# A change to a kernel

A Trainium2 kernel in raw Bass. Each change is traced through the code before it is run; then its result is given, and at the end why.

## The inputs

From the reference program:

~~~python
kernel_name = 'mk_adaln_d2_jaxref_r8_97a993'
~~~

The reference program's inputs, by name, type and shape:

~~~text
L0_attn_seq: float32 [2, 1024, 128]
L0_attn_g_norm: float32 [128]
L0_attn_W_qkv: float32 [128, 3072]
L0_attn_W_out: float32 [1024, 128]
L0_attn_pm: float32 [2, 16, 16, 64]
L0_ffn_gate_w: float32 [64, 128]
L0_ffn_gate_bias: float32 [64]
L0_ffn_Wg: float32 [64, 88, 128]
L0_ffn_Wu: float32 [64, 88, 128]
L0_ffn_Wd: float32 [64, 128, 88]
L0_ffn_Sg: float32 [176, 128]
L0_ffn_Su: float32 [176, 128]
L0_ffn_Sd: float32 [128, 176]
L0_c: float32 [2, 128]
L0_wmod: float32 [128, 768]
L1_attn_norm_w: float32 [128]
L1_attn_op_w: float32 [128, 128]
L1_attn_op_b: float32 [128]
L1_attn_f_in_w: float32 [514, 64]
L1_attn_f_conv_w: float32 [384, 4]
L1_attn_f_conv_b: float32 [384]
L1_attn_f_dt_bias: float32 [2]
L1_attn_f_A_log: float32 [2]
L1_attn_f_D: float32 [2]
L1_attn_f_gnorm_w: float32 [128]
L1_attn_f_outp_w: float32 [64, 128]
L1_attn_b_in_w: float32 [514, 64]
L1_attn_b_conv_w: float32 [384, 4]
L1_attn_b_conv_b: float32 [384]
L1_attn_b_dt_bias: float32 [2]
L1_attn_b_A_log: float32 [2]
L1_attn_b_D: float32 [2]
L1_attn_b_gnorm_w: float32 [128]
L1_attn_b_outp_w: float32 [64, 128]
L1_ffn_w_router: float32 [128, 16]
L1_ffn_b_router: float32 [16]
L1_ffn_w1: float32 [512, 128]
L1_ffn_b1: float32 [512]
L1_ffn_w2: float32 [128, 512]
L1_ffn_b2: float32 [128]
L1_c: float32 [2, 128]
L1_wmod: float32 [128, 768]
~~~

## The kernel

This version passes the check below. Parts that the changes do not touch are left out, as marked.

~~~python
from contextlib import ExitStack
import numpy as np
import concourse.bass as bass
from concourse import mybir
F32 = mybir.dt.float32
F32R = mybir.dt.float32r
BF16 = mybir.dt.bfloat16
ALU = mybir.AluOpType
ACT = mybir.ActivationFunctionType
AX = mybir.AxisListType
P = 128
BATCH, SEQ = 2, 1024
TOK = BATCH * SEQ
TILES = TOK // P
BLK = 512
BLKS = TOK // BLK
HEADS, DH, SEG, PM = 16, 64, 64, 16
PAIRS = HEADS // 2
KEYS = SEG + PM
ITER = 256
# ... lines 21 to 28 left out
CONVPAD = 6
# ... lines 30 to 34 left out
def alloc(nc, ctx):
    def sb(name, shape, dt=F32):
        return ctx.enter_context(nc.sbuf_tensor(name, shape, dt))
    def ps(name, shape, dt=F32):
        return ctx.enter_context(nc.psum_tensor(name, shape, dt))
    def sem(name):
        return ctx.enter_context(nc.semaphore(name))
    return sb, ps, sem
def stage_modulation(nc, d, g):
    with ExitStack() as ctx:
        sb, ps, sem = alloc(nc, ctx)
        ct = sb("ct", [P, 2, BATCH])
        st = sb("st", [P, 2, BATCH])
        wmod = sb("wmod", [P, 2, 6 * P])
        mag = sb("mag", [P, 2, 2, BATCH])
        sgn = sb("sgn", [P, 2, 2, BATCH])
        mp = ps("mp", [P, 2, 6, BATCH])
        s_c, s_x, s_silu, s_mod, s_dve = sem("m_c"), sem("m_x"), sem("m_silu"), sem("m_mod"), sem("m_dve")
        block = ctx.enter_context(nc.Block())
        @block.sync
        def _(sp):
            sp.dma_start(ct[:, :, :], d["ct"]).then_inc(s_c, 16)
            sp.dma_start(wmod[:, :, :], d["wmod"]).then_inc(s_c, 16)
            sp.dma_start(g.X[:, :], d["xT"]).then_inc(s_x, 16)
# ... lines 59 to 69 left out
        def _(pe):
            pe.wait_ge(s_silu, 1)
            for layer in range(2):
                for v in range(6):
                    mm = nc.tensor.matmul(mp[:, layer, v, :], wmod[:, layer, v * P:(v + 1) * P],
                                          st[:, layer, :], start=True, stop=True)
            mm.then_inc(s_mod, 1)
        @block.vector
        def _(dve):
# ... lines 79 to 85 left out
            for n, v in enumerate((1, 4)):
                nc.vector.tensor_scalar(g.mod[:, :, v, :], g.mod[:, :, v, :], 1.0, None, ALU.add).then_inc(s_dve, 1)
# ... lines 88 to 92 left out
            nc.vector.tensor_scalar(sgn[:, :, :, :], sgn[:, :, :, :], -1.0, None, ALU.add).then_inc(s_dve, 1)
            dve.wait_ge(s_dve, 11)
            nc.vector.tensor_scalar(mag[:, :, :, :], mag[:, :, :, :], 0.25, None, ALU.max).then_inc(s_dve, 1)
            dve.wait_ge(s_dve, 12)
            nc.vector.tensor_tensor(gates, mag[:, :, :, :], sgn[:, :, :, :], ALU.mult).then_inc(s_dve, 1)
def stage_norm(nc, g, tag, layer, half, rms=None, residual=None, loads=(), splits=()):
    norms = 2 if rms else 1
    scale, shift = (1, 0) if half == 0 else (4, 3)
    with ExitStack() as ctx:
        sb, ps, sem = alloc(nc, ctx)
        D, XN, SQ = (sb(tag + n, [P, TOK]) for n in ("D", "XN", "SQ"))
        ST, R = sb(tag + "ST", [P, norms, TILES]), sb(tag + "R", [P, norms, TILES])
        RH, RL = (sb(tag + n, [P, norms, TILES], F32R) for n in ("RH", "RL"))
# ... lines 106 to 119 stand in the diff
        def cols(b):
            return slice(b * BLK, (b + 1) * BLK)
        @block.sync
        def _(sp):
            for dst, src in loads:
                sp.dma_start(dst, src).then_inc(s_load, 16)
            if loads:
                sp.wait_ge(s_load, 16 * len(loads))
        @block.tensor
        def _(pe):
            def mean_square(n, b):
                i = ORDER.index((n, b))
                pe.wait_ge(s_sq, i + 1)
                if i >= 2:
                    pe.wait_ge(s_root, i - 1)
                for t in range(TB):
                    at = slice(b * BLK + t * P, b * BLK + (t + 1) * P)
                    mm = nc.tensor.matmul(ms_ps[:, i % 2, t:t + 1], SQ[:, at], g.mean_col[:, :], start=True, stop=True)
# ... lines 138 to 154 stand in the diff
                if b >= 2:
                    broadcast(0, b - 2)
            for i in range(3, len(ORDER)):
                mean_square(*ORDER[i])
                broadcast(*ORDER[i - 1])
            broadcast(*ORDER[-1])
        @block.scalar
        def _(act):
            nc.scalar.preload_act_table(ACT.Sqrt)
            def root(n, b):
                i = ORDER.index((n, b))
                act.wait_ge(s_ms, i + 1)
                nc.scalar.activation(ST[:, n, TB * b:TB * (b + 1)], ms_ps[:, i % 2, 0:TB], ACT.Sqrt,
# ... lines 168 to 174 stand in the diff
            done = 0
            for i, (n, b) in enumerate(ORDER):
                if n == 0:
                    act.wait_ge(s_cent, b + 1)
                    nc.scalar.activation(SQ[:, cols(b)], d_ps[:, b % 2, :], ACT.Square).then_inc(s_sq, 1)
                else:
                    modulate(b)
                    done += 1
                    act.wait_ge(s_h, b + 1)
                    act.wait_ge(s_ms, ORDER.index((0, b)) + 1)
                    nc.scalar.activation(SQ[:, cols(b)], g.H[:, cols(b)], ACT.Square).then_inc(s_sq, 1)
                if i >= 1:
                    root(*ORDER[i - 1])
                if 4 <= i < 4 + len(splits):
                    if i == 4:
                        act.wait_ge(s_load, 16 * len(loads))
                    raw, high, _ = splits[i - 4]
                    nc.scalar.activation(high, raw, ACT.Copy).then_inc(s_high, 1)
            root(*ORDER[-1])
            for b in range(done, BLKS):
                modulate(b)
        @block.gpsimd
        def _(pool):
            for i, (n, b) in enumerate(ORDER):
                pool.wait_ge(s_inv, 4 * i + 3)
                if i >= 2:
                    pool.wait_ge(s_r, i - 1)
# ... lines 202 to 206 left out
        def _(dve):
            def inverse(n, b):
                i, tiles = ORDER.index((n, b)), slice(TB * b, TB * (b + 1))
                dve.wait_ge(s_root, i + 1)
                nc.vector.reciprocal(R[:, n, tiles], ST[:, n, tiles]).then_inc(s_inv, 1)
                dve.wait_ge(s_inv, 4 * i + 1)
                nc.vector.tensor_copy(RH[:, n, tiles], R[:, n, tiles]).then_inc(s_inv, 1)
                dve.wait_ge(s_inv, 4 * i + 2)
                nc.vector.tensor_tensor(RL[:, n, tiles], R[:, n, tiles], RH[:, n, tiles], ALU.subtract).then_inc(s_inv, 1)
                if i >= 2:
                    dve.wait_ge(s_r, i - 1)
                nc.vector.tensor_tensor(DH[:, i % 2, :].rearrange("p (t k) -> p t k", t=TB),
                                        g.ident[:, :].unsqueeze(1).broadcast_to([P, TB, P]),
                                        RH[:, n, tiles].unsqueeze(2).broadcast_to([P, TB, P]), ALU.mult).then_inc(s_inv, 1)
            def apply(n, b):
# ... lines 222 to 233 stand in the diff
                        for c in range(BLKS):
# ... lines 235 to 241 stand in the diff
                    inverse(*ORDER[i - 1])
                if i >= 2:
                    apply(*ORDER[i - 2])
                if 5 <= i < 5 + len(splits):
                    raw, high, low = splits[i - 5]
                    dve.wait_ge(s_high, i - 4)
                    nc.vector.tensor_tensor(low, raw, high, ALU.subtract)
            inverse(*ORDER[-1])
            for n, b in ORDER[-2:]:
                apply(n, b)
NEIGHBOUR = [i ^ 1 for i in range(32)]
def attention_loads(d, g, sb):
# ... lines 254 to 261 left out
    loads = [(g.Y[:, :], d["wqk"]), (a.wv[:, :], d["wv"]), (a.wo[:, :, :], d["wo"]),
             (a.pmk[:, :, :], d["pmk"]), (a.maskb[:, :], d["maskb"]), (a.identb[:, :], d["identb"])]
    for par in range(2):
        for seg in range(SEGS):
            loads.append((a.V[SEG:KEYS, par, seg, :], d["pmv"]))
    wqk = g.Y[:, :].rearrange("p (a b) -> p a b", b=P)
    halves = [slice(0, PAIRS), slice(PAIRS, 2 * PAIRS)]
    splits = [(a.wv[:, :], a.wvh[:, :], a.wvl[:, :])] + [(wqk[:, h, :], a.wqkh[:, h, :], a.wqkl[:, h, :]) for h in halves]
    return a, loads, splits
def stage_attention(nc, d, g, a):
    with ExitStack() as ctx:
        sb, ps, sem = alloc(nc, ctx)
# ... lines 274 to 276 left out
        T = sb("T", [P, 2, 2, ITER])
        S = sb("S", [P, 2, 2, ITER])
# ... lines 279 to 283 left out
        PR = sb("PR", [P, 4, QG, KEYS])
        PT = sb("PT", [KEYS, 4, QG, P])
        OT = sb("OT", [P, 2, PAIRS, ITER])
# ... lines 287 to 291 left out
        s_pm, s_gh, s_gl, s_cs = (sem("a_" + n) for n in ("pm", "gh", "gl", "cs"))
        s_qk, s_rot, s_sin, s_add = (sem("a_" + n) for n in ("qk", "rot", "sin", "add"))
        s_v, s_vev = sem("a_v"), sem("a_vev")
        s_sc, s_mx, s_nm, s_exp, s_sum, s_rc, s_pr = (sem("a_" + n) for n in ("sc", "mx", "nm", "exp", "sum", "rc", "pr"))
        s_tr, s_ptev, s_av, s_oev, s_y, s_yev = (sem("a_" + n) for n in ("tr", "ptev", "av", "oev", "y", "yev"))
# ... lines 297 to 311 left out
        def _(sp):
            def load(n, par):
                src = d["cs"][bass.ds(n, 1), :, :].rearrange("o p n -> (o p) n")
# ... lines 315 to 324 left out
        def _(pe):
            def scores(it, par, u):
# ... lines 327 to 332 left out
                for j in range(QG):
                    for s in range(2):
                        mm = nc.tensor.matmul(
# ... lines 336 to 339 left out
                mm.then_inc(s_sc, 1)
            def transposes(U, u):
# ... lines 342 to 344 left out
                for j in range(QG):
                    mm = nc.tensor.transpose(pt_bank[0:KEYS, u % 2, j, :], PR[:, u % 4, j, :], g.ident[:, :])
                mm.then_inc(s_tr, 1)
            def values(U, u, it, par):
# ... lines 349 to 354 left out
                for j in range(QG):
                    for s in range(2):
                        for odd in range(2):
                            head = 2 * (QG * hh + j) + odd
                            mm = nc.tensor.matmul(o_bank[DH * odd:DH * (odd + 1), j, SEG * s:SEG * (s + 1)],
                                                  V[:, par, 2 * sp_ + s, head * DH:(head + 1) * DH],
                                                  PT[:, (u - 1 + odd) % 4, j, SEG * s:SEG * (s + 1)], start=True, stop=True)
                mm.then_inc(s_av, 1)
            def project_qk(n, par, i):
                if not (isinstance(n, int) and n == 0 and i < 2):
                    pe.wait_ge(s_rot, 2 * (n * ROPES + i - 1))
                for h in range(2):
# ... lines 367 to 369 left out
                    mm = nc.tensor.matmul(out, wqkl[:, c, :], Gh[:, par, :], start=False, stop=True)
                mm.then_inc(s_qk, 1)
# ... lines 372 to 378 left out
            def project_out(it, par, vdone):
                pe.wait_ge(s_oev, (it + 1) * (UNITS // 2))
                pe.wait_ge(s_vev, vdone)
                for hp in range(PAIRS):
                    mm = nc.tensor.matmul(v_bank[:, 0:ITER], wo[:, hp, :], OT[:, par, hp, :],
                                          start=(hp == 0), stop=(hp == PAIRS - 1))
                mm.then_inc(s_y, 1)
# ... lines 386 to 426 left out
        def _(dve):
            def low_block(n, par):
# ... lines 429 to 431 left out
                nc.vector.tensor_tensor(Gl[:, par, :], g.U[:, bass.ds(n * ITER, ITER)], Gh[:, par, :], ALU.subtract).then_inc(s_gl, 1)
# ... lines 433 to 442 left out
            def softmax_a(it, u):
# ... lines 444 to 446 left out
                nc.vector.tensor_reduce(MX[:, u % 2, :], S, AX.X, ALU.max).then_inc(s_mx, 1)
# ... lines 448 to 451 left out
            def softmax_b(it, u):
                U = it * UNITS + u
                dve.wait_ge(s_exp, U + 1)
                nc.vector.tensor_reduce(SM[:, u % 2, :], PR[:, u % 4, :, :], AX.X, ALU.add).then_inc(s_sum, 1)
# ... lines 456 to 481 left out
        def _(pool):
# ... lines 483 to 489 left out
            def add(n, par, i):
# ... lines 491 to 494 left out
                if i % 4 < 2:
                    nc.gpsimd.tensor_tensor(Q[:, par, two, :], T[:, i % 2, :, :], S[:, i % 2, :, :], ALU.add).then_inc(s_add, 1)
                else:
                    nc.gpsimd.tensor_tensor(K[:, par, two, :, 0:SEG], T[:, i % 2, :, :].rearrange("p h (s k) -> p h s k", s=SEGS),
                                            S[:, i % 2, :, :].rearrange("p h (s k) -> p h s k", s=SEGS), ALU.add).then_inc(s_add, 1)
# ... lines 500 to 512 left out
        def _(act):
# ... lines 514 to 523 left out
            def take_pt(U, u, it):
# ... lines 525 to 527 left out
                nc.scalar.activation(PT[:, u % 4, :, :], pt_bank[0:KEYS, u % 2, :, :], ACT.Copy).then_inc(s_ptev, 1)
            def take_v(n, par, v):
# ... lines 530 to 532 left out
                for s in range(2):
                    nc.scalar.activation(V[0:SEG, par, 2 * (v // 2) + s, 512 * (v % 2):512 * (v % 2 + 1)],
                                         v_bank[SEG * s:SEG * (s + 1), :], ACT.Copy).then_inc(s_vev, 1)
            def take_o(U, u, it, par):
# ... lines 537 to 539 left out
                nc.scalar.activation(OT[:, par, QG * hh:QG * (hh + 1), P * sp_:P * (sp_ + 1)], o_bank[:, :, :],
                                     ACT.Copy).then_inc(s_oev, 1)
            def take_y(it):
                act.wait_ge(s_y, it + 3)
                nc.scalar.activation(g.Y[:, bass.ds(it * ITER, ITER)], v_bank[:, 0:ITER], ACT.Copy).then_inc(s_yev, 1)
            def high_block(n, par):
                if not (isinstance(n, int) and n < 2):
                    act.wait_ge(s_v, (n - 1) * (VH // 2))
                nc.scalar.activation(Gh[:, par, :], g.U[:, bass.ds(n * ITER, ITER)], ACT.Copy).then_inc(s_gh, 1)
# ... lines 549 to 579 left out
def stage_route(nc, d, g, r, e):
    with ExitStack() as ctx:
        sb, ps, sem = alloc(nc, ctx)
# ... lines 583 to 591 left out
        SP = sb("SP", [P, TILES, 2, EXPERTS])
        lg = ps("lg", [P, 2, TILES // 2, EXPERTS])
        rt = ps("rt", [P, 2, 4, P])
        s_lg, s_sig, s_v, s_tr, s_ev, s_hh = (sem("r_" + n) for n in ("lg", "sig", "v", "tr", "ev", "hh"))
# ... lines 596 to 601 left out
        def _(pe):
            for t in range(TILES):
                mm = nc.tensor.matmul(lg[:, t // 8, t % 8, :], g.H[:, t * P:(t + 1) * P], gate[:, :], start=True, stop=True)
                if t % 8 == 7:
                    mm.then_inc(s_lg, 1)
            pe.wait_ge(s_v, ROUTE_STEPS)
            for q in range(TILES // 4):
                if q >= 2:
                    pe.wait_ge(s_ev, q - 1)
                for t in range(4):
                    mm = nc.tensor.transpose(rt[:, q % 2, t, :], SP[:, 4 * q + t, :, :], g.ident[:, :])
                mm.then_inc(s_tr, 1)
        @block.gpsimd
        def _(pool):
# ... lines 616 to 619 left out
            for n in range(AHEAD):
                pool.wait_ge(e.s_wh, n + 1)
                nc.gpsimd.tensor_tensor(e.WL[:, n, :, :], e.W[:, n, 0:3, :], e.WH[:, n, 0:3, :], ALU.subtract).then_inc(e.s_wl, 1)
        @block.scalar
        def _(act):
# ... lines 625 to 628 left out
            for b in range(BLKS):
                cols = slice(b * BLK, (b + 1) * BLK)
                nc.scalar.activation(g.Hh[:, cols], g.H[:, cols], ACT.Copy).then_inc(s_hh, 1)
            for n in range(AHEAD):
                act.wait_ge(e.s_ld[n], 16)
                nc.scalar.activation(e.WH[:, n, :, :], e.W[:, n, :, :], ACT.Copy).then_inc(e.s_wh, 1)
            for q in range(TILES // 4):
                act.wait_ge(s_tr, q + 1)
                nc.scalar.activation(g.RT[:, q * BLK:(q + 1) * BLK].rearrange("p (t k) -> p t k", t=4),
                                     rt[:, q % 2, :, :], ACT.Copy).then_inc(s_ev, 1)
        @block.vector
        def _(dve):
# ... lines 641 to 659 left out
            step(nc.vector.tensor_reduce(per_group(CNT), grouped(EQ), AX.X, ALU.add))
            step(nc.vector.scalar_tensor_tensor(out=LOW[:, :, :], in0=EQ[:, :, :], scalar=-BIG, in1=SF[:, :, :],
                                                op0=ALU.mult, op1=ALU.add))
            step(nc.vector.tensor_reduce(per_group(M2), grouped(LOW), AX.X, ALU.max))
            step(nc.vector.tensor_scalar(CNT[:, :, :], CNT[:, :, :], 2.0, -BIG, ALU.is_lt, ALU.mult))
            step(nc.vector.tensor_tensor(CNT[:, :, :], CNT[:, :, :], M1[:, :, :], ALU.add))
            step(nc.vector.tensor_tensor(M2[:, :, :], M2[:, :, :], CNT[:, :, :], ALU.max))
            step(nc.vector.tensor_tensor(GA[:, :, 0:GROUPS], M1[:, :, :], M2[:, :, :], ALU.add))
# ... lines 668 to 673 left out
            step(nc.vector.tensor_scalar(LOW[:, :, :], LOW[:, :, :], 0.0, None, ALU.add))
# ... lines 675 to 680 left out
            step(nc.vector.tensor_reduce(WS[:, :], SF[:, :, :], AX.X, ALU.add))
            step(nc.vector.tensor_scalar(WS[:, :], WS[:, :], 1e-20, None, ALU.add))
# ... lines 683 to 687 left out
            step(nc.vector.tensor_tensor(SP[:, :, 1, :], SF[:, :, :], RH[:, :, :], ALU.subtract))
            assert n == ROUTE_STEPS, n
ROUTE_STEPS = 90
def stage_experts(nc, d, g, e):
# ... lines 692 to 695 left out
    with ExitStack() as ctx:
        sb, ps, sem = alloc(nc, ctx)
        W, WH, WL = e.W, e.WH, e.WL
        zero = sb("zero", [P, BLK], BF16)
        SG, TT = (sb(n, [P, 2, BLK]) for n in ("SG", "TT"))
        HH = sb("HH", [P, 4, BLK])
        HHh, HHl = (sb(n, [P, 4, BLK], F32R) for n in ("HHh", "HHl"))
        g_ps, u_ps, rb_ps, acc = (ps(n, [P, 2, BLK]) for n in ("g_ps", "u_ps", "rb_ps", "acc"))
        s_ld, s_wh, s_wl = e.s_ld, e.s_wh, e.s_wl
        s_z, s_g, s_u, s_rb, s_silu, s_t, s_hh, s_hi, s_lo, s_down, s_out = (
            sem("e_" + n) for n in ("z", "g", "u", "rb", "silu", "t", "hh", "hi", "lo", "down", "out"))
# ... lines 707 to 719 left out
        def cols(half, tb):
            return slice((half * TBS + tb) * BLK, (half * TBS + tb + 1) * BLK)
# ... lines 722 to 727 left out
        def _(sp):
            def body(half, n, k, uses, c):
# ... lines 730 to 732 left out
                sp.dma_start(W[:, k, :, :].rearrange("p a b -> p (a b)"),
                             d["w4"][bass.ds(n - half * CHUNKS, 1), :, :].rearrange("o p n -> (o p) n")).then_inc(s_ld[k], 16)
            runs(sp, body)
        @block.gpsimd
        def _(pool):
            def body(half, n, k, uses, c):
# ... lines 739 to 741 left out
                nc.gpsimd.tensor_tensor(WL[:, k, :, :], W[:, k, 0:3, :], WH[:, k, 0:3, :], ALU.subtract).then_inc(s_wl, 1)
            runs(pool, body)
        @block.tensor
        def _(pe):
# ... lines 746 to 760 left out
            def body(half, n, k, uses, c):
                for tb in range(TBS):
# ... lines 763 to 772 left out
                    three(u_ps[:, tb, :], k, 1, hi, lo, True, True).then_inc(s_u, 1)
# ... lines 774 to 786 left out
        def _(act):
            nc.scalar.preload_act_table(ACT.Silu)
            def round_weights(n, k, uses):
# ... lines 790 to 792 left out
                nc.scalar.activation(WH[:, k, :, :], W[:, k, :, :], ACT.Copy).then_inc(s_wh, 1)
            def high(U, j):
# ... lines 795 to 797 left out
                nc.scalar.activation(HHh[:, j, :], HH[:, j, :], ACT.Copy).then_inc(s_hi, 1)
            def take_sums(half):
                act.wait_ge(s_down, (half + 1) * CHUNKS * TBS)
                for tb in range(TBS):
                    nc.scalar.activation(g.Y[:, cols(half, tb)], acc[:, tb, :], ACT.Copy).then_inc(s_out, 1)
            def body(half, n, k, uses, c):
                for tb in range(TBS):
# ... lines 805 to 809 left out
                    if not early(U, 1):
                        high(U - 1, (j - 1) % 4)
# ... lines 812 to 816 left out
            high(ALL * TBS - 1, 3)
            take_sums(1)
        @block.vector
        def _(dve):
            nc.vector.memset(zero[:, :], 0.0).then_inc(s_z, 1)
            def low(U, j):
# ... lines 823 to 825 left out
                nc.vector.tensor_tensor(HHl[:, j, :], HH[:, j, :], HHh[:, j, :], ALU.subtract).then_inc(s_lo, 1)
            def body(half, n, k, uses, c):
                for tb in range(TBS):
                    U, j = n * TBS + tb, (2 * k + tb) % 4
                    dve.wait_ge(s_silu, U + 1)
                    dve.wait_ge(s_u, U + 1)
                    nc.vector.tensor_tensor(TT[:, tb, :], SG[:, tb, :], u_ps[:, tb, :], ALU.mult).then_inc(s_t, 1)
                    if not early(U, 1):
                        low(U - 1, (j - 1) % 4)
# ... lines 835 to 841 left out
            low(ALL * TBS - 1, 3)
def stage_moe(nc, d, g, r):
    with ExitStack() as ctx:
        sb, _, _ = alloc(nc, ctx)
        g.RT = sb("RT", [P, TOK], F32R)
        g.Hh, g.Hl = sb("Hh", [P, TOK], F32R), sb("Hl", [P, TOK], F32R)
        _, _, sem = alloc(nc, ctx)
        e = Shared()
        e.W = sb("W", [P, RING, 4, P])
        e.WH, e.WL = sb("WH", [P, RING, 4, P], F32R), sb("WL", [P, RING, 3, P], F32R)
        e.s_ld = [sem(f"e_ld{k}") for k in range(RING)]
        e.s_wh, e.s_wl = sem("e_wh"), sem("e_wl")
        stage_route(nc, d, g, r, e)
        stage_experts(nc, d, g, e)
W2 = SEQ + CONVPAD
DIRS = 2
def mamba_loads(d, sb):
# ... lines 859 to 864 stand in the diff
               (m.cb[:, :, :], d["cb"]), (m.dtb[:, :], d["dtb"]), (m.al[:, :], d["alog"]), (m.tri[:, :, :], d["tri"]),
               (m.wp[:, :, :], d["wp"]), (m.op[:, :], d["opT"])]
# ... lines 867 to 881 stand in the diff
        SHIFT = (3, 0)
        FAR = (-2, 2)
        block = ctx.enter_context(nc.Block())
        def blocks(eng, body):
            with eng.Fori(0, BATCH) as b:
                with eng.Fori(0, SEQ // BLK) as h:
                    for j in range(JOBS):
                        body(b, h, j, (b * (SEQ // BLK) + h) * JOBS + j)
        @block.sync
        def _(sp):
            for b in range(BATCH):
                t0 = b * SEQ
                for dst, src in ((U2[0:HD, 0, b, 3:3 + SEQ], g.U[0:HD, t0:t0 + SEQ]),
                                 (U2[HD:P, 0, b, 4:3 + SEQ], g.U[0:HD, t0:t0 + SEQ - 1]),
                                 (U2[0:HD, 1, b, 0:SEQ], g.U[HD:P, t0:t0 + SEQ]),
                                 (U2[HD:P, 1, b, 0:SEQ - 1], g.U[HD:P, t0 + 1:t0 + SEQ])):
                    sp.dma_start(dst, src).then_inc(s_u2, 16)
        @block.gpsimd
# ... lines 900 to 905 stand in the diff
        def _(pe):
# ... lines 907 to 928 stand in the diff
            for k in range(2):
                for dr in range(DIRS):
                    nc.tensor.matmul(sum_ps[:, k, 2 * dr:2 * dr + 2, :], m.tri[:, 2 * dr + k, :],
                                     m.AA[:, :, 2 * dr:2 * dr + 2].rearrange("p t h -> p h t"), start=True, stop=True)
            nc.tensor.matmul(sum_ps[:, 2, :, :], g.ones[:, :], m.AA[:, :, :].rearrange("p t h -> p h t"),
                             start=True, stop=True).then_inc(s_sum, 1)
# ... lines 935 to 940 stand in the diff
            act.wait_ge(s_v, 4)
            nc.scalar.activation(LN[:, :, :], W1[:, :, :], ACT.Ln).then_inc(s_act, 1)
            nc.scalar.preload_act_table(ACT.Silu)
            def job(b, h, j, J):
                dr, c = j // 4, j % 4
                act.wait_ge(s_job, J + 1)
                at = bass.ds(b * SEQ + h * BLK, BLK)
                if c < 3:
                    nc.scalar.activation(m.XBC[:, dr, c, at], job_ps[:, j % 4, :], ACT.Silu, bias=cb[:, dr, c:c + 1]).then_inc(s_ev, 1)
                else:
                    nc.scalar.activation(m.SZ[:, dr, at], job_ps[:, j % 4, :], ACT.Silu).then_inc(s_ev, 1)
            blocks(act, job)
            act.wait_ge(s_sum, 1)
            nc.scalar.activation(m.EX[:, :, :, :], sum_ps[:, :, :, :], ACT.Exp).then_inc(s_act, 1)
        @block.vector
        def _(dve):
            n = 0
            def step(ins):
                nonlocal n
                ins.then_inc(s_v, 1)
                n += 1
                dve.wait_ge(s_v, n)
            for dr in range(DIRS):
# ... lines 964 to 969 stand in the diff
            step(nc.vector.tensor_tensor(NV[:, :, :], NV[:, :, :], VV[:, :, :], ALU.min))
            dve.wait_ge(s_act, 2)
            step(nc.vector.tensor_scalar(W1[:, :, :], E[:, :, :], 1.0, None, ALU.add))
            step(nc.vector.tensor_scalar(DD[:, :, :], W1[:, :, :], -1.0, None, ALU.add))
            step(nc.vector.tensor_scalar(IZ[:, :, :], DD[:, :, :], 0.0, None, ALU.is_equal))
            step(nc.vector.tensor_tensor(DD[:, :, :], DD[:, :, :], IZ[:, :, :], ALU.add))
            step(nc.vector.reciprocal(DD[:, :, :], DD[:, :, :]))
            dve.wait_ge(s_act, 3)
            step(nc.vector.tensor_tensor(LN[:, :, :], LN[:, :, :], IZ[:, :, :], ALU.add))
            step(nc.vector.tensor_tensor(LN[:, :, :], LN[:, :, :], E[:, :, :], ALU.mult))
            step(nc.vector.tensor_tensor(LN[:, :, :], LN[:, :, :], DD[:, :, :], ALU.mult))
            step(nc.vector.scalar_tensor_tensor(out=m.DT[:, :, :], in0=VV[:, :, :], scalar=0.0, in1=LN[:, :, :],
                                                op0=ALU.max, op1=ALU.add))
# ... lines 983 to 986 left out
def stage_mamba_scan(nc, g, m):
    SEQS, STEPS = DIRS * BATCH, SEQ // P
    with ExitStack() as ctx:
        sb, ps, sem = alloc(nc, ctx)
# ... lines 991 to 1003 left out
        (s_z, s_cp, s_ar, s_t, s_d, s_ed, s_bt, s_gm, s_dx, s_ds, s_mt, s_y, s_y1, s_y2, s_h1, s_h2, s_yt, s_yev) = (
            sem("s_" + n) for n in ("z", "cp", "ar", "t", "d", "ed", "bt", "gm", "dx", "ds", "mt", "y", "y1", "y2", "h1",
# ... lines 1006 to 1009 left out
        def tile(i, q):
            dr, b = q // BATCH, q % BATCH
            return i + b * STEPS if dr == 0 else i * -1 + (b * STEPS + STEPS - 1)
        def at(i, q, n=P):
            return bass.ds(tile(i, q) * n, n)
# ... lines 1015 to 1026 left out
        def heads(i, q, kind):
            dr = q // BATCH
            return m.EX[:, kind, 2 * dr:2 * dr + 2, bass.ds(tile(i, q), 1)].broadcast_to([P, 2, HD])
        LAST = (STEPS - 1, SEQS - 1)
        @block.scalar
        def _(act):
            nc.scalar.preload_act_table(ACT.Exp)
            def copy(i, q, U):
                if not early(U, SEQS):
                    act.wait_ge(s_y, U - (SEQS - 1))
                nc.scalar.activation(CP[:, q, :, :], m.XBC[:, q // BATCH, :, at(i, q)], ACT.Copy).then_inc(s_cp, 1)
            def body(i, q, U):
# ... lines 1039 to 1043 left out
                act.wait_ge(s_d, U + 1)
# ... lines 1045 to 1048 left out
                nc.scalar.activation(BT[:, q, :], d_ps[:, q % 2, 2, :], ACT.Copy).then_inc(s_bt, 1)
            def take_y(i, q, U):
                act.wait_ge(s_yt, U + 1)
                nc.scalar.activation(m.YB[:, q // BATCH, at(i, q)], yt_ps[:, q % 2, 0, :], ACT.Copy).then_inc(s_yev, 1)
# ... lines 1053 to 1058 left out
        def _(pool):
            def decays(i, q, U):
                dr = q // BATCH
                if not early(U):
                    pool.wait_ge(s_d, U - 1)
                shape = [P, 2, P]
                nc.gpsimd.tensor_tensor(AR[:, q % 2, :, :], m.tri[:, 2 * dr, :].unsqueeze(1).broadcast_to(shape),
                                        m.AA[:, bass.ds(tile(i, q), 1), 2 * dr:2 * dr + 2].rearrange("p o h -> p h o")
# ... lines 1067 to 1082 left out
        def _(pe):
            def phase1(i, q, U):
                dr, k = q // BATCH, q % 2
# ... lines 1086 to 1093 left out
                nc.tensor.matmul(d_ps[:, k, 0:2, :], m.tri[:, 2 * dr + 1, :], AR[:, k, :, :], start=True, stop=True)
                nc.tensor.transpose(d_ps[:, k, 2, :], CP[:, q, 1, :], g.ident[:, :]).then_inc(s_d, 1)
# ... lines 1096 to 1128 left out
        def _(dve):
            nc.vector.memset(HST[:, :, :, :], 0.0).then_inc(s_z, 1)
            def body(i, q, U):
                dr, k = q // BATCH, q % 2
                dve.wait_ge(s_t, U + 1)
                nc.vector.tensor_tensor(GM[:, k, :], t_ps[:, k, 1, :], m.tri[:, 2 * dr, :], ALU.mult).then_inc(s_gm, 1)
# ... lines 1135 to 1137 left out
                nc.vector.tensor_tensor(DX[:, k, :, :], t_ps[:, k, 0, :].rearrange("p (h c) -> p h c", h=2),
                                        m.DT[:, bass.ds(tile(i, q), 1), 2 * dr:2 * dr + 2].rearrange("p o h -> p h o")
# ... lines 1140 to 1146 left out
            def result(i, q, U):
# ... lines 1148 to 1154 left out
                nc.vector.tensor_tensor(YT[:, k, :, :], two(0), YT[:, k, :, :], ALU.add).then_inc(s_y2, 1)
                dve.wait_ge(s_h1, U + 1)
                nc.vector.tensor_tensor(HST[:, q, :, :], two(2), HD1[:, k, :, :], ALU.add).then_inc(s_h2, 1)
# ... lines 1158 to 1160 left out
def stage_mamba_output(nc, g, m):
    with ExitStack() as ctx:
        sb, ps, sem = alloc(nc, ctx)
        wp, op = m.wp, m.op
        YG = sb("YG", [P, DIRS, TOK])
        SQ = sb("oSQ", [P, 2, BLK])
        CAT = sb("CAT", [P, 2, BLK])
        ms_ps, r_ps = ps("oms", [P, 2, BLK]), ps("or", [P, 2, BLK])
        cat_ps, o_ps = ps("cat_ps", [P, 2, BLK]), ps("oo_ps", [P, 2, BLK])
        s_dl = sem("o_dl")
        s_g1, s_g2, s_sq, s_ms, s_st, s_r, s_b, s_yn, s_cat, s_cc, s_o, s_out = (
            sem("o_" + n) for n in ("g1", "g2", "sq", "ms", "st", "r", "b", "yn", "cat", "cc", "o", "out"))
# ... lines 1173 to 1176 left out
        DH, DL = sb("oDH", [P, 2, TB, P], F32R), sb("oDL", [P, 2, TB, P], F32R)
        GN, DS = (g.vec["gn_f"], g.vec["gn_b"]), (g.vec["D_f"], g.vec["D_b"])
        def cols(n):
            return slice((n // 2) * BLK, (n // 2 + 1) * BLK)
# ... lines 1181 to 1187 left out
        def _(pe):
            def mean_square(n):
# ... lines 1190 to 1192 left out
                for t in range(TB):
                    mm = nc.tensor.matmul(ms_ps[:, n % 2, t:t + 1], SQ[:, n % 2, t * P:(t + 1) * P], g.mean_col[:, :],
                                          start=True, stop=True)
                mm.then_inc(s_ms, 1)
            def broadcast(n):
                if n >= 2:
                    pe.wait_ge(s_yn, n - 1)
                pe.wait_ge(s_r, 4 * (n + 1))
                nc.tensor.matmul(r_ps[:, n % 2, :], g.onesr[:, :], DH[:, n % 2, :, :], start=True, stop=False)
                pe.wait_ge(s_dl, n + 1)
                nc.tensor.matmul(r_ps[:, n % 2, :], g.onesr[:, :], DL[:, n % 2, :, :], start=False, stop=True).then_inc(s_b, 1)
            def project(n):
                blk, dr = n // 2, n % 2
# ... lines 1206 to 1219 left out
        def _(act):
# ... lines 1221 to 1226 left out
            def root(n):
                act.wait_ge(s_ms, n + 1)
                nc.scalar.activation(ST[:, n, :], ms_ps[:, n % 2, 0:TB], ACT.Sqrt, bias=g.eps5).then_inc(s_st, 1)
            def take_cat(n):
                blk = n // 2
                if n % 2:
# ... lines 1233 to 1235 left out
                    nc.scalar.activation(CAT[:, blk % 2, :], cat_ps[:, blk % 2, :], ACT.Copy).then_inc(s_cc, 1)
            steps((square, 0), (root, 1), (take_cat, 3))
        @block.gpsimd
        def _(pool):
            def gate(n):
                dr = n % 2
                pool.wait_ge(s_g1, n + 1)
                nc.gpsimd.tensor_tensor(YG[:, dr, cols(n)], YG[:, dr, cols(n)], m.SZ[:, dr, cols(n)], ALU.mult).then_inc(s_g2, 1)
            def diagonal(n):
                pool.wait_ge(s_r, 4 * n + 3)
# ... lines 1246 to 1251 left out
        def _(dve):
            def skip(n):
                dr = n % 2
                nc.vector.scalar_tensor_tensor(out=YG[:, dr, cols(n)], in0=m.XBC[:, dr, 0, cols(n)], scalar=DS[dr],
                                               in1=m.YB[:, dr, cols(n)], op0=ALU.mult, op1=ALU.add).then_inc(s_g1, 1)
            def inverse(n):
                dve.wait_ge(s_st, n + 1)
                nc.vector.reciprocal(R[:, n, :], ST[:, n, :]).then_inc(s_r, 1)
                dve.wait_ge(s_r, 4 * n + 1)
                nc.vector.tensor_copy(RH[:, n, :], R[:, n, :]).then_inc(s_r, 1)
                dve.wait_ge(s_r, 4 * n + 2)
                nc.vector.tensor_tensor(RL[:, n, :], R[:, n, :], RH[:, n, :], ALU.subtract).then_inc(s_r, 1)
                if n >= 2:
                    dve.wait_ge(s_b, n - 1)
                nc.vector.tensor_tensor(DH[:, n % 2, :, :], g.ident[:, :].unsqueeze(1).broadcast_to([P, TB, P]),
                                        RH[:, n, :].unsqueeze(2).broadcast_to([P, TB, P]), ALU.mult).then_inc(s_r, 1)
            def normalise(n):
# ... lines 1269 to 1271 left out
                nc.vector.scalar_tensor_tensor(out=y, in0=y, scalar=GN[n % 2], in1=r_ps[:, n % 2, :],
                                               op0=ALU.mult, op1=ALU.mult).then_inc(s_yn, 1)
            def finish(n):
                blk = n // 2
                if n % 2:
                    dve.wait_ge(s_o, blk + 1)
                    nc.vector.scalar_tensor_tensor(out=g.Y[:, cols(n)], in0=o_ps[:, blk % 2, :], scalar=g.vec["op_b"],
                                                   in1=g.H[:, cols(n)], op0=ALU.add, op1=ALU.add).then_inc(s_out, 1)
            steps((skip, 0), (inverse, 2), (normalise, 3), (finish, 5))
def stage_mamba(nc, g, m):
    with ExitStack() as ctx:
        sb, _, _ = alloc(nc, ctx)
        m.XBC, m.SZ = sb("XBC", [P, DIRS, 3, TOK]), sb("SZ", [P, DIRS, TOK])
        m.DT, m.AA, m.EX = sb("DT", [P, TILES, 4]), sb("AA", [P, TILES, 4]), sb("EX", [P, 3, 4, TILES])
        stage_mamba_project(nc, g, m)
        with ExitStack() as inner:
            m.YB = inner.enter_context(nc.sbuf_tensor("YB", [P, DIRS, TOK], F32))
# ... lines 1289 to 1297 left out
def stage_ffn(nc, g, f, out):
    CH = HID1 // P
    with ExitStack() as ctx:
        sb, ps, sem = alloc(nc, ctx)
# ... lines 1302 to 1304 left out
        PA, PR = sb("PA", [P, TILES, BLOCKS16 + FTOP]), sb("fPR", [P, TILES, BLOCKS16 + FTOP])
        T8, MK = sb("fT8", [P, TILES, 8]), sb("MK", shape, BF16)
        MKT = sb("MKT", [BLOCKS16, TOK], BF16)
        HR = sb("HR", [P, CH, TOK])
        lg = ps("flg", [P, 512])
        mt_ps = ps("mt_ps", [BLOCKS16, 8, P], BF16)
        h_ps, mb_ps, y_ps = ps("fh", [P, 2, BLK]), ps("fmb", [P, 2, BLK]), ps("fy", [P, 2, BLK])
        s_lg, s_v, s_exp, s_mt, s_mev, s_h, s_hr, s_mb, s_hm, s_y, s_yb, s_x, s_out = (
            sem("f_" + n) for n in ("lg", "v", "exp", "mt", "mev", "h", "hr", "mb", "hm", "y", "yb", "x", "out"))
        JOBS = BLKS * CH
        def cols(b):
            return slice(b * BLK, (b + 1) * BLK)
        block = ctx.enter_context(nc.Block())
        @block.sync
        def _(sp):
            for b in range(BLKS):
                sp.wait_ge(s_x, b + 1)
                sp.dma_start(out[:, cols(b)], g.X[:, cols(b)]).then_inc(s_out, 16)
            sp.wait_ge(s_out, 16 * BLKS)
        @block.tensor
        def _(pe):
            for t in range(TILES):
                mm = nc.tensor.matmul(lg[:, t * BLOCKS16:(t + 1) * BLOCKS16], g.H[:, t * P:(t + 1) * P], wr[:, :],
                                      start=True, stop=True)
            mm.then_inc(s_lg, 1)
            for J in range(JOBS):
                if J >= 2:
                    pe.wait_ge(s_hr, J - 1)
                nc.tensor.matmul(h_ps[:, J % 2, :], w1[:, (J % CH) * P:(J % CH + 1) * P], g.H[:, cols(J // CH)],
                                 start=True, stop=True).then_inc(s_h, 1)
            pe.wait_ge(s_v, FFN_STEPS)
            for half in range(2):
                if half:
                    pe.wait_ge(s_mev, 1)
                for t in range(8):
                    mm = nc.tensor.transpose(mt_ps[:, t, :], MK[:, 8 * half + t, :], identb[:, :])
                mm.then_inc(s_mt, 1)
            for J in range(JOBS + 1):
# ... lines 1343 to 1348 left out
                if J >= 1:
# ... lines 1350 to 1354 left out
                    mm = nc.tensor.matmul(y_ps[:, b % 2, :], w2[:, c, :], HR[:, c, cols(b)], start=(c == 0), stop=(c == CH - 1))
                    if c == CH - 1:
                        mm.then_inc(s_y, 1)
        @block.scalar
        def _(act):
            nc.scalar.preload_act_table(ACT.Exp)
            for J in range(JOBS):
# ... lines 1362 to 1364 left out
                act.wait_ge(s_h, J + 1)
                nc.scalar.activation(HR[:, J % CH, cols(J // CH)], h_ps[:, J % 2, :], ACT.Relu,
                                     bias=b1[:, J % CH:J % CH + 1]).then_inc(s_hr, 1)
            for half in range(2):
                act.wait_ge(s_mt, half + 1)
                nc.scalar.activation(MKT[:, half * SEQ:(half + 1) * SEQ].rearrange("e (t k) -> e t k", t=8),
                                     mt_ps[:, :, :], ACT.Copy).then_inc(s_mev, 1)
            for b in range(BLKS):
                act.wait_ge(s_y, b + 1)
                nc.scalar.activation(g.Y[:, cols(b)], y_ps[:, b % 2, :], ACT.Identity, bias=g.vec["b2"]).then_inc(s_yb, 1)
        @block.vector
        def _(dve):
# ... lines 1377 to 1385 left out
            step(nc.vector.tensor_tensor(V[:, :, :], lg[:, 0:TILES * BLOCKS16].rearrange("p (t e) -> p t e", t=TILES),
                                         br[:, :].unsqueeze(1).broadcast_to(shape), ALU.add))
            step(nc.vector.tensor_reduce(MX[:, :], V[:, :, :], AX.X, ALU.max))
            step(nc.vector.tensor_tensor(V[:, :, :], V[:, :, :], over(MX), ALU.subtract))
# ... lines 1390 to 1393 left out
            step(nc.vector.tensor_reduce(SM[:, :], V[:, :, :], AX.X, ALU.add))
# ... lines 1395 to 1402 left out
            for J in range(JOBS):
                at = HR[:, J % CH, cols(J // CH)]
                dve.wait_ge(s_mb, J + 1)
                dve.wait_ge(s_hr, J + 1)
                nc.vector.tensor_tensor(at, at, mb_ps[:, J % 2, :], ALU.mult).then_inc(s_hm, 1)
            for b in range(BLKS):
                batch = b * BLK // SEQ
                dve.wait_ge(s_yb, b + 1)
                nc.vector.scalar_tensor_tensor(out=g.X[:, cols(b)], in0=g.Y[:, cols(b)],
                                               scalar=g.mod[:, 1, 5, batch:batch + 1], in1=g.X[:, cols(b)],
                                               op0=ALU.mult, op1=ALU.add).then_inc(s_x, 1)
FFN_STEPS = 43
VECS = ("g_norm", "norm_w", "op_b", "b2", "gn_f", "gn_b", "D_f", "D_b")
def program(nc, d, out):
    with ExitStack() as ctx:
        sb, _, _ = alloc(nc, ctx)
        g = Shared()
        g.X, g.H, g.U, g.Y = (sb(n, [P, TOK]) for n in ("X", "H", "U", "Y"))
        g.mod, g.vecs = sb("mod", [P, 2, 6, BATCH]), sb("vecs", [P, len(VECS)])
        g.ident, g.center, g.ones = (sb(n, [P, P]) for n in ("ident", "center", "ones"))
        g.onesr = sb("onesr", [P, P], F32R)
        g.mean_col, g.eps = sb("mean_col", [P, 1]), sb("eps", [P, 2])
        g.eps5, g.eps_machine = g.eps[:, 0:1], g.eps[:, 1:2]
        g.vec = {n: g.vecs[:, i:i + 1] for i, n in enumerate(VECS)}
        stage_modulation(nc, d, g)
        with ExitStack() as scope:
            a, loads, splits = attention_loads(d, g, alloc(nc, scope)[0])
            stage_norm(nc, g, "n0", 0, 0, rms=(g.vec["g_norm"], g.eps_machine), loads=loads, splits=splits)
            stage_attention(nc, d, g, a)
        with ExitStack() as scope:
            r, loads = route_loads(d, alloc(nc, scope)[0])
            stage_norm(nc, g, "n1", 0, 1, residual=(0, 2), loads=loads)
# ... lines 1435 to 1441 stand in the diff
            stage_norm(nc, g, "n3", 1, 1, residual=(1, 2), loads=loads)
            stage_ffn(nc, g, f, out)
def constants():
    def bits(a):
        return np.ascontiguousarray((np.ascontiguousarray(a, np.float32).view(np.uint32) >> 16).astype(np.uint16))
    inv = (1.0 / np.float32(10000.0) ** (np.arange(0, DH, 2, dtype=np.float32) / np.float32(DH))).astype(np.float32)
    ang = np.repeat(np.arange(SEQ, dtype=np.float32)[:, None] * inv, 2, axis=-1)
    sign = np.where(np.arange(DH) % 2 == 0, np.float32(-1), np.float32(1))
    cs = np.stack([np.cos(ang), np.sin(ang) * sign])
    cs = np.tile(cs.transpose(2, 1, 0), (2, BATCH, 1))
# ... lines 1452 to 1466 left out
def layouts(x, sel):
# ... lines 1468 to 1494 left out
    L["wz"] = np.stack([np.concatenate([m[:, 0:P], np.zeros((HD, P), m.dtype)]) for m in inw], 1)
    wdt = np.zeros((P, 4), np.float32)
    wdt[0:HD, 0:2], wdt[HD:P, 2:4] = inw[0][:, 4 * P:], inw[1][:, 4 * P:]
    L["wdt"] = wdt
    cw = [a[f"L1_attn_{k}_conv_w"].T for k in dirs]
    L["cw"] = np.stack([np.stack([np.repeat(m[[3 - 2 * q, 2 - 2 * q]], HD, axis=0) for q in range(2)], 1) for m in cw], 1)
    L["cb"] = np.stack([a[f"L1_attn_{k}_conv_b"].reshape(3, P).T for k in dirs], 1)
    L["dtb"] = np.broadcast_to(np.concatenate([a[f"L1_attn_{k}_dt_bias"] for k in dirs]), (P, 4))
# ... lines 1503 to 1511 left out
def kernel(**inputs):
# ... lines 1513 to 1523 left out
    return np.ascontiguousarray(r.results[0]["out_xT"].T).reshape(BATCH, SEQ, P)
~~~

## The check

Each version is built for the chip and then run in the instruction-level simulator with its race detector on. The run must end, and the outputs must be finite and agree with the reference within bounds. A version can fail by a data race, a semaphore race, a deadlock, NaN or inf, wrong values, a read of memory that it has not written, or a refusal by the build. The simulator fills memory that was never written with NaN and refuses most reads of bytes that still belong to an earlier tile. The race detector takes semaphore waits and drains, with what follows from them, as order. Queue order serves between TensorE's matmuls and transposes, except in the row-tile case below; on another engine it does not order a compute instruction's write after an earlier compute instruction's read, whatever the distance. It also counts as data races, when nothing orders them, two engines on one PSUM bank and 32-partition quadrant, reads included; two matmuls from different row tiles of one tiling mode into one bank and quadrant; and two Pool instructions in which different Q7 cores both read or both write the same 16 partitions, the cores being counted from each operand's start partition. A wait on an engine's compute instruction covers its earlier compute instructions. Most reads of SBUF or PSUM bytes last written under another tensor's name are refused, padding included.

## Change 1, to the kernel above

~~~diff
--- before.py
+++ after.py
@@ -106,14 +106,13 @@
         DH, DL = (sb(tag + n, [P, 2, BLK], F32R) for n in ("DH", "DL"))
         d_ps, ms_ps, r_ps = (ps(tag + n, [P, 2, BLK]) for n in ("d_ps", "ms_ps", "r_ps"))
         s_cent, s_d, s_sq, s_ms, s_root, s_inv = (sem(tag + n) for n in ("cent", "d", "sq", "ms", "root", "inv"))
-        s_r, s_xn, s_h = (sem(tag + n) for n in ("r", "xn", "h"))
+        s_r, s_ap, s_h = (sem(tag + n) for n in ("r", "ap", "h"))
         s_dl = sem(tag + "dl")
-        s_u = sem(tag + "u") if rms else None
-        s_res = sem(tag + "res") if residual else None
         s_load = sem(tag + "load") if loads else None
         s_high = sem(tag + "high") if splits else None
         block = ctx.enter_context(nc.Block())
         TB = BLK // P
+        RES = BLKS if residual else 0
         ORDER = [(0, b) for b in range(BLKS)]
         if rms:
             ORDER = [(0, 0), (0, 1), (0, 2), (0, 3), (1, 0), (1, 1), (1, 2), (1, 3)]
@@ -138,17 +137,17 @@
                 mm.then_inc(s_ms, 1)
             def broadcast(n, b):
                 i = ORDER.index((n, b))
-                for m, c in ORDER[max(i - 2, 0):max(i - 1, 0)]:
-                    pe.wait_ge(s_xn if m == 0 else s_u, c + 1)
+                if i >= 2:
+                    pe.wait_ge(s_ap, i - 1)
                 pe.wait_ge(s_inv, 4 * (i + 1))
                 nc.tensor.matmul(r_ps[:, i % 2, :], g.onesr[:, :], DH[:, i % 2, :], start=True, stop=False)
                 pe.wait_ge(s_dl, i + 1)
                 nc.tensor.matmul(r_ps[:, i % 2, :], g.onesr[:, :], DL[:, i % 2, :], start=False, stop=True).then_inc(s_r, 1)
             for b in range(BLKS):
                 if residual:
-                    pe.wait_ge(s_res, b + 1)
+                    pe.wait_ge(s_d, b + 1)
                 if b >= 2:
-                    pe.wait_ge(s_d, b - 1)
+                    pe.wait_ge(s_d, RES + b - 1)
                 nc.tensor.matmul(d_ps[:, b % 2, :], g.center[:, :], g.X[:, cols(b)], start=True, stop=True).then_inc(s_cent, 1)
                 if b >= 1:
                     mean_square(0, b - 1)
@@ -168,7 +167,7 @@
                                      bias=(rms[1] if n else g.eps5)).then_inc(s_root, 1)
             def modulate(b):
                 batch = b * BLK // SEQ
-                act.wait_ge(s_xn, b + 1)
+                act.wait_ge(s_ap, b + 1)
                 nc.scalar.activation(g.H[:, cols(b)], XN[:, cols(b)], ACT.Identity,
                                      scale=g.mod[:, layer, scale, batch:batch + 1],
                                      bias=g.mod[:, layer, shift, batch:batch + 1]).then_inc(s_h, 1)
@@ -222,12 +221,12 @@
                 i = ORDER.index((n, b))
                 dve.wait_ge(s_r, i + 1)
                 if n == 0:
-                    dve.wait_ge(s_d, b + 1)
-                    nc.vector.tensor_tensor(XN[:, cols(b)], D[:, cols(b)], r_ps[:, i % 2, :], ALU.mult).then_inc(s_xn, 1)
+                    dve.wait_ge(s_d, RES + b + 1)
+                    nc.vector.tensor_tensor(XN[:, cols(b)], D[:, cols(b)], r_ps[:, i % 2, :], ALU.mult).then_inc(s_ap, 1)
                 else:
                     dve.wait_ge(s_h, b + 1)
                     nc.vector.scalar_tensor_tensor(out=g.U[:, cols(b)], in0=g.H[:, cols(b)], scalar=rms[0],
-                                                   in1=r_ps[:, i % 2, :], op0=ALU.mult, op1=ALU.mult).then_inc(s_u, 1)
+                                                   in1=r_ps[:, i % 2, :], op0=ALU.mult, op1=ALU.mult).then_inc(s_ap, 1)
             for i, (n, b) in enumerate(ORDER):
                 if n == 0:
                     if residual and b == 0:
@@ -235,7 +234,7 @@
                             batch = c * BLK // SEQ
                             nc.vector.scalar_tensor_tensor(out=g.X[:, cols(c)], in0=g.Y[:, cols(c)],
                                                            scalar=g.mod[:, residual[0], residual[1], batch:batch + 1],
-                                                           in1=g.X[:, cols(c)], op0=ALU.mult, op1=ALU.add).then_inc(s_res, 1)
+                                                           in1=g.X[:, cols(c)], op0=ALU.mult, op1=ALU.add).then_inc(s_d, 1)
                     dve.wait_ge(s_sq, ORDER.index((0, b)) + 1)
                     nc.vector.tensor_copy(D[:, cols(b)], d_ps[:, b % 2, :]).then_inc(s_d, 1)
                 if i >= 1:
@@ -859,6 +858,7 @@
     m = Shared()
     m.wx, m.cw = sb("wx", [P, DIRS, 3 * P]), sb("cw", [P, DIRS, 2, 3 * P])
     m.wz, m.wdt = sb("wz", [P, DIRS, P]), sb("wdt", [P, 4])
+    m.wzh, m.wzl = (sb(n, [P, DIRS, P], F32R) for n in ("wzh", "wzl"))
     m.cb, m.dtb, m.al = sb("cb", [P, DIRS, 3]), sb("dtb", [P, 4]), sb("al", [P, 4])
     m.tri, m.wp, m.op = sb("tri", [P, 4, P]), sb("wp", [P, DIRS, HD]), sb("op", [P, P])
     return m, [(m.wx[:, :, :], d["wxbc"]), (m.cw[:, :, :, :], d["cw"]), (m.wz[:, :, :], d["wz"]), (m.wdt[:, :], d["wdt"]),
@@ -867,15 +867,18 @@
 def stage_mamba_project(nc, g, m):
     with ExitStack() as ctx:
         sb, ps, sem = alloc(nc, ctx)
-        U2 = sb("U2", [P, DIRS, BATCH, W2])
+        U2h, U2l = (sb(n, [P, DIRS, BATCH, W2], F32R) for n in ("U2h", "U2l"))
+        U2 = U2l[:, :, :, :].bitcast(F32)
+        wch, wcl = (sb(n, [P, DIRS, 2, 3 * P], F32R) for n in ("wch", "wcl"))
         wc = sb("wc", [P, DIRS, 2, 3 * P])
-        wx, cw, wz, wdt, cb, dtb, al = m.wx, m.cw, m.wz, m.wdt, m.cb, m.dtb, m.al
+        wx, cw, wdt, cb, dtb, al = m.wx, m.cw, m.wdt, m.cb, m.dtb, m.al
         A = sb("A", [P, 4])
         shape = [P, TILES, 4]
         VV, NV, E, W1, DD, IZ, LN = (sb(n, shape) for n in ("VV", "NV", "E", "W1", "DD", "IZ", "LN"))
         job_ps = ps("job_ps", [P, 4, BLK])
         dt_ps = ps("dt_ps", shape)
         sum_ps = ps("sum_ps", [P, 3, 4, TILES])
+        s_u2h, s_u2l, s_wch, s_wcl = (sem("p_" + n) for n in ("u2h", "u2l", "wch", "wcl"))
         s_u2, s_pad, s_wc, s_dt, s_v, s_act, s_job, s_ev, s_sum = (
             sem("p_" + n) for n in ("u2", "pad", "wc", "dt", "v", "act", "job", "ev", "sum"))
         JOBS = 4 * DIRS
@@ -900,6 +903,7 @@
         def _(pool):
             nc.gpsimd.memset(U2[0:HD, 0, :, 0:3], 0.0).then_inc(s_pad, 1)
             nc.gpsimd.memset(U2[HD:P, 0, :, 0:4], 0.0).then_inc(s_pad, 1)
+            nc.gpsimd.memset(U2[:, 0, :, 3 + SEQ:W2], 0.0).then_inc(s_pad, 1)
             nc.gpsimd.memset(U2[0:HD, 1, :, SEQ:W2], 0.0).then_inc(s_pad, 1)
             nc.gpsimd.memset(U2[HD:P, 1, :, SEQ - 1:W2], 0.0).then_inc(s_pad, 1)
         @block.tensor
@@ -907,22 +911,21 @@
             for t in range(TILES):
                 mm = nc.tensor.matmul(dt_ps[:, t, :], g.U[:, t * P:(t + 1) * P], wdt[:, :], start=True, stop=True)
             mm.then_inc(s_dt, 1)
-            pe.wait_ge(s_pad, 4)
-            pe.wait_ge(s_u2, 128)
-            pe.wait_ge(s_wc, 1)
+            pe.wait_ge(s_wcl, 1)
+            pe.wait_ge(s_u2l, DIRS * BATCH)
             def job(b, h, j, J):
                 dr, c = j // 4, j % 4
                 pe.wait_ge(s_ev, J + 1)
                 base = dr * BATCH * W2 + SHIFT[dr]
-                flat = U2[:, :, :, :].rearrange("p a b c -> p (a b c)")
-                if c < 3:
-                    for q in range(2):
-                        mm = nc.tensor.matmul(job_ps[:, j % 4, :], wc[:, dr, q, c * P:(c + 1) * P],
-                                              flat[:, bass.ds(b * W2 + h * BLK + (base + q * FAR[dr]), BLK)],
-                                              start=(q == 0), stop=(q == 1))
-                else:
-                    mm = nc.tensor.matmul(job_ps[:, j % 4, :], wz[:, dr, :],
-                                          flat[:, bass.ds(b * W2 + h * BLK + base, BLK)], start=True, stop=True)
+                high, low = (t[:, :, :, :].rearrange("p a b c -> p (a b c)") for t in (U2h, U2l))
+                pairs = 2 if c < 3 else 1
+                for q in range(pairs):
+                    wh, wl = ((wch[:, dr, q, c * P:(c + 1) * P], wcl[:, dr, q, c * P:(c + 1) * P]) if c < 3 else
+                              (m.wzh[:, dr, :], m.wzl[:, dr, :]))
+                    at = bass.ds(b * W2 + h * BLK + (base + q * FAR[dr]), BLK)
+                    nc.tensor.matmul(job_ps[:, j % 4, :], wh, high[:, at], start=(q == 0), stop=False)
+                    nc.tensor.matmul(job_ps[:, j % 4, :], wh, low[:, at], start=False, stop=False)
+                    mm = nc.tensor.matmul(job_ps[:, j % 4, :], wl, high[:, at], start=False, stop=(q == pairs - 1))
                 mm.then_inc(s_job, 1)
             blocks(pe, job)
             pe.wait_ge(s_v, PROJECT_STEPS)
@@ -935,6 +938,13 @@
         @block.scalar
         def _(act):
             act.sem_inc(s_ev, 4)
+            act.wait_ge(s_wc, 1)
+            nc.scalar.activation(wch[:, :, :, :], wc[:, :, :, :], ACT.Copy).then_inc(s_wch, 1)
+            act.wait_ge(s_pad, 5)
+            act.wait_ge(s_u2, 128)
+            for dr in range(DIRS):
+                for b in range(BATCH):
+                    nc.scalar.activation(U2h[:, dr, b, :], U2[:, dr, b, :], ACT.Copy).then_inc(s_u2h, 1)
             nc.scalar.activation(A[:, :], al[:, :], ACT.Exp).then_inc(s_act, 1)
             act.wait_ge(s_v, 3)
             nc.scalar.activation(E[:, :, :], NV[:, :, :], ACT.Exp).then_inc(s_act, 1)
@@ -964,6 +974,12 @@
                 mm = nc.vector.tensor_tensor(wc[:, dr, :, :], cw[:, dr, :, :],
                                              wx[:, dr, :].unsqueeze(1).broadcast_to([P, 2, 3 * P]), ALU.mult)
             mm.then_inc(s_wc, 1)
+            dve.wait_ge(s_wch, 1)
+            nc.vector.tensor_tensor(wcl[:, :, :, :], wc[:, :, :, :], wch[:, :, :, :], ALU.subtract).then_inc(s_wcl, 1)
+            for dr in range(DIRS):
+                for b in range(BATCH):
+                    dve.wait_ge(s_u2h, dr * BATCH + b + 1)
+                    nc.vector.tensor_tensor(U2l[:, dr, b, :], U2[:, dr, b, :], U2h[:, dr, b, :], ALU.subtract).then_inc(s_u2l, 1)
             dve.wait_ge(s_dt, 1)
             step(nc.vector.tensor_tensor(VV[:, :, :], dt_ps[:, :, :], dtb[:, :].unsqueeze(1).broadcast_to(shape), ALU.add))
             step(nc.vector.tensor_scalar(NV[:, :, :], VV[:, :, :], -1.0, None, ALU.mult))
@@ -1435,7 +1451,8 @@
             stage_moe(nc, d, g, r)
         with ExitStack() as scope:
             m, loads = mamba_loads(d, alloc(nc, scope)[0])
-            stage_norm(nc, g, "n2", 1, 0, rms=(g.vec["norm_w"], g.eps5), residual=(0, 5), loads=loads)
+            stage_norm(nc, g, "n2", 1, 0, rms=(g.vec["norm_w"], g.eps5), residual=(0, 5), loads=loads,
+                       splits=[(m.wz[:, :, :], m.wzh[:, :, :], m.wzl[:, :, :])])
             stage_mamba(nc, g, m)
         with ExitStack() as scope:
             f, loads = ffn_loads(d, alloc(nc, scope)[0])
~~~

### Trace

1. The hunks, in order.
- stage_norm semaphores: `s_xn`, `s_u` merge into `s_ap`; `s_res` merges into `s_d`; `RES = BLKS if residual else 0`.
- `broadcast` waits `s_ap >= i - 1`; the centring matmul waits `s_d >= b + 1` and `RES + b - 1`.
- `modulate` waits `s_ap >= b + 1`.
- `apply` waits `s_d >= RES + b + 1` and increments `s_ap`; the residual adds increment `s_d`.
- `mamba_loads`: new F32R `wzh`, `wzl`.
- stage_mamba_project: F32R `U2h`, `U2l`; `U2` becomes an F32 bitcast of `U2l`; F32R `wch`, `wcl`; four new semaphores.
- Pool: a fifth memset, `U2[:, 0, :, 3 + SEQ:W2]`.
- PE: waits on `s_wcl`, `s_u2l`; three matmuls per pair into `job_ps`.
- ScalarE: copies into `wch` and `U2h`.
- VectorE: subtractions into `wcl` and, in place, `U2l`.
- `n2` gains one split, for `wz`.

2. `s_d`. Only VectorE increments it. With a residual, four adds give 1 to 4 and the four `D` copies give 5 to 8. PE at b=0 waits 1 (X block 0). At b=2 it waits 3, then 4+1=5, the copy out of `d_ps` bank 0. At b=3 it waits 4, then 6. `apply(0, 3)` waits 8. Without a residual (n0), RES=0 and the values are the old ones. The counts match.

3. `s_ap`. VectorE applies in ORDER sequence, so apply number i brings it to i+1. `broadcast` at i=2 waits 1, the reader of `r_ps` bank 0 at i=0. At i=7 it waits 6, the apply at i=5, bank 1. `modulate(b)` waits b+1, and ORDER begins with (0,0) to (0,3), so values 1 to 4 are the `XN` writes. Each wait names the same instruction as before.

4. The split in n2. At i=4 ScalarE waits `s_load >= 16 * len(loads)`, the full count, and writes `wzh`. At i=5 VectorE waits `s_high >= 1` and writes `wzl`. ORDER has 8 entries with rms, so both trips run. `wz` is [P, 2, 128], as are both halves. The `wzl` write has no increment, but it precedes the `s_wcl` instruction on VectorE, and PE waits on `s_wcl`, which covers it. `wzh` is covered through `s_high`.

5. Is all of `U2` written before the whole-row copy? W2 = 1030.
- Direction 0, partitions 0:64: memset 0:3, DMA 3:1027, new memset 1027:1030.
- Direction 0, partitions 64:128: memset 0:4, DMA 4:1027, new memset 1027:1030.
- Direction 1, lower: DMA 0:1024, memset 1024:1030. Upper: DMA 0:1023, memset 1023:1030.
No gap, no overlap. `s_pad` reaches 5 and `s_u2` reaches 8 × 16 = 128; ScalarE waits for both full counts. All writes go under the name `U2l`.

6. Does the new memset conflict with its Pool neighbours? The race detector counts two Pool instructions in which different Q7 cores write the same 16 partitions, cores counted from each operand's start partition. The new `memset(U2[:, 0, :, 3 + SEQ:W2])` starts at partition 0, so partitions 64:80 fall to core 4. Its neighbour `memset(U2[HD:P, 0, :, 0:4])` starts at 64, so the same partitions fall to core 0. No wait stands among the five memsets. In the old code each memset started at 0 with 64 partitions or at 64 with 64, so every group of 16 partitions always met the same core; the 128-partition start at 0 is new. The bytes are disjoint (0:4 against 1027:1030), but the rule as stated is by partitions. The Trainium skill, GPSIMD Engine Reference, says consecutive Pool instructions do not hold the cores in step. By the stated rule this is a data race, met only if the kernel builds and reaches the stage.

7. In-place subtraction. VectorE waits `s_u2h >= dr * BATCH + b + 1` (1, 2, 3, 4) before overwriting the slice ScalarE has read. PE waits `s_u2l >= 4`. For the weights the chain is `s_wc` 1, `s_wch` 1, `s_wcl` 1, which has no cycle; `s_dt` depends on none of these. The removed PE waits on `s_pad`, `s_u2`, `s_wc` follow through ScalarE.

8. Accumulation. For c<3, six matmuls go into bank j % 4 with `start` only on the first and `stop` only on the last; for c=3, three. Offsets are unchanged: the largest is 1030 + 512 + 2060 + 2 + 512 = 4116, within 4120. PSUM use is unchanged.

9. Operand types. The matmuls take F32R on both sides, written last by ScalarE or VectorE with F32R outputs. The DMAs and memsets write `U2l` through an F32 view before that. The Trainium skill does not say whether the build accepts this, so nothing rests on it.

10. SBUF space in stage_mamba_project, bytes per partition.
- program scope: X, H, U, Y 32768; mod 96; vecs 32; ident, center, ones, onesr 2048; mean_col, eps 12. Sum 34956.
- `mamba_loads`: wx 3072, cw 6144, wz 1024, wdt 16, wzh and wzl 2048, cb 24, dtb 16, al 16, tri 2048, wp 512, op 512 (HD = 64). Sum 15432.
- `stage_mamba`: XBC 49152, SZ 16384, DT 256, AA 256, EX 768. Sum 66816.
- project: U2h and U2l 2 × 16480 = 32960; wch, wcl, wc 18432; A 16; seven tiles of 256 = 1792. Sum 53200.
Total 170404 bytes, about 166 KiB, against roughly 208 KiB usable. It fits. In n2 the added 2048 bytes sit on about 82 KiB.

11. Semaphores. n2 drops two and gains `high`; the project stage rises from 9 to 13. Other stages hold more, the scan stage 18 at least.

12. Forecast. The semaphore merge keeps every wait on the same producer, the split data is fully written and ordered, and space suffices. The one fault found in the printed lines is step 6: the 128-partition memset from partition 0 stands without a wait between memsets that start at partition 64, so cores 4 to 7 and cores 0 to 3 both write partitions 64:128 of `U2l`. It holds on every schedule. A build refusal over the F32 view of an F32R tensor would come earlier but is not supported by a printed line. The expected first failure is a data race on the Pool memsets.

Verdict before the run: it fails with a data race (chance of passing: 30 in 100).

### Result

The version failed with a data race.

~~~text
RaceCondition: Serialization hazard (Pool instruction with Q7 core 0 writing SBUF partitions 64-79 then Pool instruction with Q7 core 4 writing SBUF partitions 64-79): the earlier instruction is Pool instruction #251 and engine Pool is only synchronized with Pool instructions through #249 when the current instruction issues; two Q7 cores both reading, or both writing, the same 16 SBUF partitions at the same time can corrupt data and hang the Pool engine (seen on trn2 hardware). Make the Pool engine wait for the earlier instruction's completion before it issues the current one.
Earlier instruction:
I-5608 :  PL Memset out=[dt.float32@U2l_set+263680:[[4120, 64], [1030, 2], [1, 4]]] mode=Const constant=0  update:S[p_pad]++1
Current instruction:
I-5609 :  PL Memset out=[dt.float32@U2l_set+1027:[[4120, 128], [1030, 2], [1, 3]]] mode=Const constant=0  update:S[p_pad]++1
~~~

## Trying a fix

Step 6 found this: Pool #251 zeroes `U2l` on partitions 64-127 with core 0 on 64-79, and the 128-partition memset puts core 4 there, synchronized only through #249. Halving that memset at `HD` aligns its cores with all neighbours; the `s_pad` total becomes 6.

~~~diff
--- before.py
+++ after.py
@@ -904,5 +904,6 @@
             nc.gpsimd.memset(U2[0:HD, 0, :, 0:3], 0.0).then_inc(s_pad, 1)
             nc.gpsimd.memset(U2[HD:P, 0, :, 0:4], 0.0).then_inc(s_pad, 1)
-            nc.gpsimd.memset(U2[:, 0, :, 3 + SEQ:W2], 0.0).then_inc(s_pad, 1)
+            nc.gpsimd.memset(U2[0:HD, 0, :, 3 + SEQ:W2], 0.0).then_inc(s_pad, 1)
+            nc.gpsimd.memset(U2[HD:P, 0, :, 3 + SEQ:W2], 0.0).then_inc(s_pad, 1)
             nc.gpsimd.memset(U2[0:HD, 1, :, SEQ:W2], 0.0).then_inc(s_pad, 1)
             nc.gpsimd.memset(U2[HD:P, 1, :, SEQ - 1:W2], 0.0).then_inc(s_pad, 1)
@@ -941,5 +942,5 @@
             act.wait_ge(s_wc, 1)
             nc.scalar.activation(wch[:, :, :, :], wc[:, :, :, :], ACT.Copy).then_inc(s_wch, 1)
-            act.wait_ge(s_pad, 5)
+            act.wait_ge(s_pad, 6)
             act.wait_ge(s_u2, 128)
             for dr in range(DIRS):
~~~

All six memsets now span 64 partitions from 0 or 64, so partitions 64-79 always meet core 0 and 80-95 core 1; no pair disagrees. The same bytes are zeroed, and ScalarE waits for all six increments. Space is unchanged. The remaining risk is a fault hidden later in the stage, in the in-place split, its matmuls or left-out lines; the printed chains look complete, so a pass is likely. Chance of passing: 86 in 100.

The patched version passed the check.

The pass confirms the cause and the raised count of six. The patch cures the fault: with every `U2` memset starting at 0 or 64 over 64 partitions, no group of 16 partitions changes core, so no wait is needed. It zeroes the same bytes and gives up one single instruction for two, but no overlap and no part of the change. No other printed place needs mending. The patched version was not run on a chip.

## Why change 1 failed

The check states the deciding rule: Q7 cores are counted from each operand's start partition, and different cores may not write the same 16 partitions unordered. Disjoint columns do not help. Before the change the four memsets also had no wait between them, but each half always started at its own partition, 0 or 64, so each group kept one core.

The message reports corruption and hangs seen on trn2. This kernel was not run on a chip.

The trace in hindsight. The forecast was right, and step 6 decided it. The sums of step 10 recount to 170404, but its last figure is a slip: n2 holds 81620 bytes, about 80 KiB, before the added 2048, and about 82 KiB only with them. Nothing rested on it. HD = 64 in steps 5, 6 and 10 is not printed in the code but is borne out by the message, where `U2[HD:P, ...]` starts at 64 × 4120 with 64 partitions. The result settles step 9: the build accepts the F32 view of `U2l`. The trace named no second fault, and the patched version, which keeps everything else, showed none.

To carry over. When a Pool compute instruction is added beside others, on the same tensor or on another, compare the start partitions of the operands that both write, and of those that both read. Where they give the same 16 partitions to different cores, as a start at 0 over 128 partitions does beside a start at 64, the check requires the two instructions to be ordered, even for disjoint columns. Splitting the wide one so that each group of 16 partitions keeps its core removes the need.
